# A change to a kernel

A Trainium2 kernel in raw Bass. Each change is traced through the code before it is run; then its result is given, and at the end why.

## The inputs

From the reference program:

~~~python
kernel_name = 'mk_gnn_resnorm_d1_gnn_r8_1375a5'
_drawn_inputs = setup_inputs
def setup_inputs(seed: int=0):
    np.random.seed(seed)
    _w = jnp.asarray
    def _rec_inputs():
        import jax
        import jax.numpy as jnp
        _gk = jax.random.key(seed)
        x = -0.000202 + 1 * jax.random.normal(jax.random.fold_in(_gk, 1), (6250, 128), jnp.float32)
        _s = jax.random.randint(jax.random.fold_in(_gk, 2), (50000,), 0, 6250, jnp.int32)
        _d = jax.random.randint(jax.random.fold_in(_gk, 3), (50000,), 0, 6250, jnp.int32)
        _loop = jnp.arange(6250, dtype=jnp.int32)
        src = jnp.concatenate([_s, _d, _loop])
        dst = jnp.concatenate([_d, _s, _loop])
        _o = jnp.argsort(dst, stable=True)
        src = src[_o]
        dst = dst[_o]
        edge_type_40 = jax.random.randint(jax.random.fold_in(_gk, 13), (106250,), 0, 40, jnp.int32)
        return (x, src, dst, edge_type_40)
    x, src, dst, edge_type_40 = _rec_inputs()
    def _L0_gnn_setup():
        import jax, jax.numpy as jnp
        import numpy as np
        N, E, D, R = (6250, 200000, 128, 40)
        DIFFUSION_STEPS = 1
        key = jax.random.key(seed)
        ks = jax.random.split(key, 8)
        return {'h': jax.random.normal(ks[0], (N, D), dtype=jnp.float32), 'rFeatures': jax.random.normal(ks[1], (R, D), dtype=jnp.float32), 'relation_weights': jax.random.normal(ks[2], (R, D, D), dtype=jnp.float32) * (1.0 / np.sqrt(D)), 'loop_weight': jax.random.normal(ks[3], (D, D), dtype=jnp.float32) * (1.0 / np.sqrt(D)), 'norm': jax.random.uniform(ks[4], (N, 1), dtype=jnp.float32), 'edge_src': jax.random.randint(ks[5], (E,), 0, N, dtype=jnp.int32), 'edge_dst': jax.random.randint(ks[6], (E,), 0, N, dtype=jnp.int32), 'edge_type': jax.random.randint(ks[7], (E,), 0, R, dtype=jnp.int32)}
    _L0_gnn_all = _L0_gnn_setup()
    _L0_gnn_in = {k: v for k, v in _L0_gnn_all.items() if k in ('rFeatures', 'relation_weights', 'loop_weight')}
    del _L0_gnn_all
    return {'x': x, 'src': src, 'dst': dst, 'edge_type_40': edge_type_40, 'L0_gnn_rFeatures': _L0_gnn_in['rFeatures'], 'L0_gnn_relation_weights': _L0_gnn_in['relation_weights'], 'L0_gnn_loop_weight': _L0_gnn_in['loop_weight']}
def setup_inputs(seed=0):
    import zlib
    import numpy as np
    out = dict(_drawn_inputs(seed))
    spreads = {}
    factors = {}
    for name, (base, spread) in spreads.items():
        noise = np.random.default_rng([zlib.crc32(name.encode()), seed]).standard_normal(out[name].shape)
        drawn = base * np.exp(spread * noise) if base else spread * noise
        out[name] = jnp.asarray(drawn.astype(out[name].dtype))
    for name, factor in factors.items():
        out[name] = (out[name] * factor).astype(out[name].dtype)
    return out
~~~

## The kernel

This version passes the check below. Parts that the changes do not touch are left out, as marked.

~~~python
from contextlib import ExitStack
import concourse.bass as bass
from concourse import mybir
ALU = mybir.AluOpType
AX = mybir.AxisListType
F32 = mybir.dt.float32
BF16 = mybir.dt.bfloat16
FP16 = mybir.dt.float16
I32 = mybir.dt.int32
F32R = mybir.dt.float32r
P = 128
N, E, D, R = 6250, 106250, 128, 40
EPS = 1e-05
BANK = 512
BLOCK = P
BLOCKS = -(-N // BLOCK)
LAST_ROWS = N - (BLOCKS - 1) * BLOCK
TPB = 17
TILES = BLOCKS * TPB
FULL = E // P
REST = E - FULL * P
assert TILES * P >= E
WIN = 12
COLS = R + 1
SEGS = 4
SEG = BLOCK + WIN
AHEAD = 5
COLS_T = TILES + TPB
POS = 20
POS_LOAD = 4
ROUND_SHIFT = 10
ROUND_MULT = -(-(1 << ROUND_SHIFT) // SEGS)
assert all(b * ROUND_MULT >> ROUND_SHIFT == b // SEGS for b in range(BLOCKS + 1))
HOTS = 9
HALF = 8
HALVES = [range(0, HALF), range(HALF, TPB)]
BANKS = 6
REUSE = 5
assert AHEAD >= REUSE
PAIR = 2
assert HALF % PAIR == 0
SAFE = 10
SUMS_FROM = 13
SUMS_LATE = 12
LAST_LATE = 8
LAST_SUMS_FROM = 11
LAST_SHARE = 3
FIN_LAST_AT = 10
FIN_AT, DEG_AT = 8, 16
LN_STEPS = 9
W_LOAD = 5
W_LOADS = R // W_LOAD + 1
CHECKS = 7
CLEARS = range(0, 1), range(1, 2)
USED = -(-E // P)
RAW = 2 * TPB
GROUPS = -(-TPB // 2)
HIGH_AHEAD = 4
LOW_AHEAD = 3
LAST = BLOCKS - 1
FREE_W = 25
PLAIN_BLOCKS = 5
PLAIN = PLAIN_BLOCKS * TPB
X_PARTS = 125
X_ROWS = N // X_PARTS
STAGE = 5
STAGES = X_ROWS // STAGE
assert X_PARTS * STAGE * STAGES == N
STAGE_AT = {0: (2, 5, 8, 11, 14), 1: (2, 5, 8, 11)}
STAGED_FIRST = 1
G_NODES = 448
G_CHUNKS = BLOCKS * BLOCK // G_NODES
G_RELS = 4
G_GROUPS = R // G_RELS
G_SETUP = 2
G_STEPS = 3 + R + 3 * G_CHUNKS
assert G_CHUNKS * G_NODES == BLOCKS * BLOCK and G_GROUPS * G_RELS == R
PARTS = 2
assert STAGED_FIRST + sum(len(v) for v in STAGE_AT.values()) == STAGES and PLAIN_BLOCKS >= 4
assert USED > LAST * TPB + SUMS_FROM and R % W_LOAD == 0 and FREE_W % W_LOAD == 0
def bank_of(k):
    return k % BANKS
assert all(bank_of(k) != bank_of(n % TPB) for k in range(TPB) for n in range(k + 1, k + REUSE))
def hot_of(k):
    return HOTS - 1 if k == TPB - 1 else k % (HOTS - 1)
def build(nc, x, src_main, src_rest, dst_main, dst_rest, type_main, type_rest, r_features, relation_w, loop_w, out):
    with ExitStack() as ctx:
        x_parts = nc.dram_tensor("x_parts", [N, PARTS * D], F32, kind="Internal").ap()
        def sb(name, shape, dt):
            return ctx.enter_context(nc.sbuf_tensor(name, shape, dt))
        def psum(name, shape, dt=F32):
            return ctx.enter_context(nc.psum_tensor(name, shape, dt))
        def sem(name):
            return ctx.enter_context(nc.semaphore(name))
        w = sb("w", [P, COLS, D], F32)
        loop = sb("loop", [P, D], F32)
        ident = sb("ident", [P, P], F32)
        ones = sb("ones", [P, P], F32)
# ... lines 99 to 106 left out
        def pieces(flat):
            at = 0
            while True:
                cols = yield (flat[:, at - cols:at] if at else None)
                at += cols
                assert at <= flat.shape[1]
        def pieces_in(flat):
            made = pieces(flat)
            next(made)
            return made.send
# ... lines 117 to 120 left out
        after = piece(TILES)
# ... lines 122 to 133 left out
        rows = sb("rows", [P, TPB, PARTS, D], F32R)
        x_in = sb("x_in", [X_PARTS, STAGE, D], F32)
        x_out = sb("x_out", [X_PARTS, 2, STAGE, PARTS, D], F32R)
        hot = sb("hot", [P, HOTS, R * WIN], F32R)
        hot_node = sb("hot_node", [P, TPB, WIN], BF16)
        hot_type = sb("hot_type", [P, TPB, P], BF16)
        cnt_last = sb("cnt_last", [P, LAST_ROWS], F32)
        agg_sb = sb("agg_sb", [P, BLOCK], F32)
        cnt_sb = sb("cnt_sb", [P, BLOCK], F32)
        deg = sb("deg", [P, 1], F32)
        deg_root = sb("deg_root", [P, 1], F32)
        var_eps = sb("var_eps", [P, 1], F32)
        var_root = sb("var_root", [P, 1], F32)
        norm = sb("norm", [P, 1], F32)
        h_sb = sb("h_sb", [P, D], F32)
        x_blk = sb("x_blk", [P, D], F32)
        y_sb = sb("y_sb", [P, D], F32)
        y_sum = sb("y_sum", [P, 1], F32)
        y_mid = sb("y_mid", [P, D], F32)
        rstd = sb("rstd", [P, 1], F32)
        out_sb = sb("out_sb", [P, D], F32)
        banks = [psum(f"win_ps{b}", [P, BANK]) for b in range(BANKS)]
        win_ps = [b[:, 0:COLS * WIN].rearrange("p (r n) -> p r n", n=WIN) for b in banks]
        agg_ps = psum("agg_ps", [P, BLOCK])
        fin_ps = psum("fin_ps", [P, D + 1])
        last_agg_ps = banks[3][:, 0:LAST_ROWS]
        last_fin_ps = banks[4][:, 0:D + 1]
        g_prod_ps = banks[5]
        g_turn_ps, g_agg_ps, g_cnt_ps = (
            banks[b][:, 0:n] for b, n in ((2, P), (3, G_NODES), (4, G_NODES)))
        broken_ps = fin_ps[0:1, 0:CHECKS]
        lo_ps = banks[0:2]
        edges_loaded = sem("edges_loaded")
        first_src_loaded = sem("first_src_loaded")
        src_loaded = sem("src_loaded")
        heads_loaded = sem("heads_loaded")
        w_loaded = sem("w_loaded")
# ... lines 171 to 200 left out
        hot_ready = sem("hot_ready")
        tile_done = sem("tile_done")
        copied = sem("copied")
        added = sem("added")
        merged = sem("merged")
        cleared = sem("cleared")
        sums_done = sem("sums_done")
        agg_ready = sem("agg_ready")
        fin_done = sem("fin_done")
        ln = sem("ln")
        rooted = sem("rooted")
        x_blk_loaded = sem("x_blk_loaded")
        stored = sem("stored")
        last_counted = sem("last_counted")
        def at_least(eng, s, v):
            if not isinstance(v, int) or v > 0:
                eng.wait_ge(s, v)
        def known(i, low):
            return not isinstance(i, int) or i >= low
        def known_less(i, high):
            return not isinstance(i, int) or i < high
        def seg_start(eng, block):
            if isinstance(block, int):
                return block % SEGS * SEG
            return eng.snap((block % SEGS) * SEG, min_val=0, max_val=(SEGS - 1) * SEG)
        def clear_ring(copy, segs):
            for s in segs:
                copy(ring[:, :, s * SEG:s * SEG + WIN], zeros[:])
                ins = copy(ring[:, :, s * SEG + BLOCK:(s + 1) * SEG], zeros[:])
            ins.then_inc(ring_zero, 1)
        def tiles_of(i):
            return min(TPB, USED - i * TPB) if isinstance(i, int) else TPB
        def group_of(t):
            return t // TPB * GROUPS + t % TPB // 2
        def pair_ahead(i, k, by):
            j = k // 2 + by
            return (i, j) if j < GROUPS else (i + 1, j - GROUPS)
        def stage_of(i, k):
            return STAGED_FIRST + sum(len(STAGE_AT[b]) for b in range(i)) + STAGE_AT[i].index(k)
        def pair_rows(i, j):
            n = min(2 * j + 2, tiles_of(i)) - 2 * j
            at = slice(2 * j, 2 * j + n)
            if isinstance(i, int):
                start = i % 2 * TPB + 2 * j
                return at, raw[:, start:start + n]
            start = (i % 2) * TPB + 2 * j
            return at, raw[:, bass.ds(start, n)]
        def window(eng, regs, i, k):
            if k % POS_LOAD == 0:
                n = min(POS_LOAD, TPB - k)
                at = i * POS + k
                eng.load(regs[k:k + n], pos[0:1, at:at + n] if isinstance(i, int) else pos[0:1, bass.ds(at, n)])
            return eng.snap(regs[k], min_val=0, max_val=SEGS * SEG - WIN)
        def path(eng, in_order, in_general):
            eng.wait_ge(path_known, 1)
            which = eng.alloc_register(f"path_{eng.engine.name}")
            eng.load(which, general[0:1, 0:1])
            with eng.If_eq(which, 0):
                in_order()
            with eng.Else():
                in_general()
        def g_tiles(tile):
            def loop_on(eng):
                tile(0)
                with eng.Fori(1, TILES) as t:
                    tile(t)
            return loop_on
        def column(t):
            return slice(t, t + 1) if isinstance(t, int) else bass.ds(t, 1)
        def nodes(c):
            return slice(c * BLOCK, (c + 1) * BLOCK) if isinstance(c, int) else bass.ds(c * BLOCK, BLOCK)
        def g_finish(eng, step):
            step(3, False, False, False, True)
            with eng.Fori(4, BLOCKS + 1) as i:
                step(i, False, False, False, True)
            for i in range(BLOCKS + 1, BLOCKS + 3):
                step(i, False, False, False, True)
# ... lines 278 to 290 left out
            def stage_load(n):
                sp.dma_start(x_in[:], x_v[:, n * STAGE:(n + 1) * STAGE]).then_inc(stage_loaded, 16)
# ... lines 293 to 306 left out
            def in_order():
                for n in range(STAGES):
                    sp.wait_ge(stage_low, n + 1)
                    if n + 1 < STAGES:
                        stage_load(n + 1)
                    sp.dma_start(parts_v[:, n * STAGE:(n + 1) * STAGE], x_out[:, n % 2].bitcast(F32)).then_inc(
                        staged[n % 2], 16)
            def g_load(t):
                if not isinstance(t, int):
                    sp.wait_ge(g_step, t * G_STEPS + G_SETUP)
                sp.dma_start(g_src[:], src[:, column(t)]).then_inc(g_idx, 16)
            path(sp, in_order, lambda: g_tiles(g_load)(sp))
        @block.gpsimd
        def _(pool):
# ... lines 321 to 333 left out
            def gather(t):
# ... lines 335 to 338 left out
                if t >= PLAIN:
                    if t == PLAIN:
                        for h in range(2):
                            pool.wait_ge(staged[h], len(range(h, STAGES, 2)) * 16)
                    pool.wait_ge(tile_done, t - TPB + 1)
                    pool.indirect_dma_start(
# ... lines 345 to 354 left out
            def in_order():
                pool.wait_ge(src_loaded, 2 * 16)
                for t in range(TPB, USED):
                    gather(t)
            def g_gather():
                pool.indirect_dma_start(g_rows, None, x, bass.IndirectOffsetOnAxis(ap=g_src[:], axis=0)).then_inc(
                    g_gathered, 16)
            def in_general():
                for k in range(TPB):
                    pool.wait_ge(gathered[k], 16)
                pool.wait_ge(g_step, G_SETUP)
                pool.wait_ge(g_idx, 16)
                g_gather()
                want, then = (pool.alloc_register(f"g_want{n}") for n in range(2))
                pool.reg_mov(then, 2 * 16)
                with pool.Fori(1, TILES):
                    pool.reg_mov(want, then)
                    pool.wait_ge(g_idx, want)
                    pool.reg_add(then, want, 16)
                    g_gather()
            path(pool, in_order, in_general)
        @block.scalar
        def _(act):
# ... lines 378 to 387 left out
            def stage_high_part(n):
                act.wait_ge(stage_loaded, (n + 1) * 16)
                if n >= 2:
                    act.wait_ge(staged[n % 2], n // 2 * 16)
                nc.scalar.copy(x_out[:, n % 2, :, 0], x_in[:]).then_inc(stage_high, 1)
            def high(i, j):
                at, whole = pair_rows(i, j)
                for k in range(at.start, at.stop):
                    act.wait_ge(gathered[k], (i + 1) * 16)
                nc.scalar.copy(rows[:, at, 0], whole).then_inc(high_done, 1)
            regs = [act.alloc_register(f"act_pos{k}") for k in range(TPB)]
            def step(i, tiles, sums, late, fin):
                if tiles and isinstance(i, int):
                    act.wait_ge(pos_ready, 16)
                for k in range(TPB):
                    if tiles and k < tiles_of(i):
                        t = i * TPB + k
                        if k % 2 == 0:
                            ahead, j = pair_ahead(i, k, HIGH_AHEAD)
                            if isinstance(ahead, int) and ahead < PLAIN_BLOCKS:
                                high(ahead, j)
                        if k == 0:
                            if isinstance(i, int) and i == 0:
                                act.wait_ge(ring_zero, len(CLEARS))
                            if known(i, 1):
                                act.wait_ge(cleared, i)
                        if isinstance(i, int) and k in STAGE_AT.get(i, ()):
                            stage_high_part(stage_of(i, k))
                        start = window(act, regs, i, k)
                        act.wait_ge(tile_done, t + 1)
                        at_least(act, copied, t)
                        nc.scalar.copy(ring[:, :, bass.ds(start + 1, WIN - 1)],
                                       win_ps[bank_of(k)][:, :, 1:WIN]).then_inc(copied, 1)
                    if late and k == 8:
                        c = i - 2
                        if known(i, 3):
                            act.wait_ge(merged, i - 2)
                        at_least(act, fin_done, c)
                        if not tiles or not known(i, 3):
                            act.wait_ge(copied, min(i * TPB, USED))
                            act.wait_ge(added, min(i * TPB, USED))
                        s = seg_start(act, c)
                        nc.scalar.copy(cnt_sb[:], ring[:, R, bass.ds(s, BLOCK)] if not isinstance(s, int) else
                                       ring[:, R, s:s + BLOCK]).then_inc(agg_ready, 1)
                    if late and k == (SUMS_LATE - 1 if known_less(i, LAST) else LAST_LATE):
                        act.wait_ge(sums_done, i - 1)
                        nc.scalar.copy(agg_sb[:], agg_ps[:]).then_inc(agg_ready, 1)
                    if fin:
                        c = i - 3
                        if k == 5:
                            act.wait_ge(ln, c * LN_STEPS + 1)
                            nc.scalar.sqrt(deg_root[:], deg[:]).then_inc(rooted, 1)
                        if k == 10 and known_less(i, BLOCKS + 2):
                            act.wait_ge(ln, c * LN_STEPS + 4)
                            nxt = x[(c + 1) * P:min((c + 2) * P, N), :] if isinstance(c, int) else x[
                                bass.ds((c + 1) * P, P), :]
                            act.dma_start(x_blk[0:nxt.shape[0], :], nxt).then_inc(x_blk_loaded, 16)
                        if k == 12:
                            act.wait_ge(ln, c * LN_STEPS + 7)
                            nc.scalar.sqrt(var_root[:], var_eps[:]).then_inc(rooted, 1)
                        if k == 16:
                            act.wait_ge(ln, (c + 1) * LN_STEPS)
                            to = out[c * P:min((c + 1) * P, N), :] if isinstance(c, int) else out[bass.ds(c * P, P), :]
                            act.dma_start(to, out_sb[0:to.shape[0], :]).then_inc(stored, 16)
            def g_turn(t):
                act.wait_ge(g_turned, t + 1)
                nc.scalar.copy(g_rows_t, g_turn_ps).then_inc(g_copied, 1)
            def g_finish_step(i, tiles, sums, late, fin):
                c = i - 3
                act.wait_ge(g_step, G_SETUP + TILES * G_STEPS)
                at_least(act, fin_done, c)
                nc.scalar.copy(cnt_sb[:], g_cnt[:, nodes(c)]).then_inc(agg_ready, 1)
                act.wait_ge(sums_done, c + 1)
                nc.scalar.copy(agg_sb[:], agg_ps[:]).then_inc(agg_ready, 1)
                step(i, tiles, sums, late, fin)
            def in_general():
                g_tiles(g_turn)(act)
                g_finish(act, g_finish_step)
            def root_of_degree(c):
                act.wait_ge(ln, c * LN_STEPS + 1)
                nc.scalar.sqrt(deg_root[:], deg[:]).then_inc(rooted, 1)
            def next_x(c):
                n = min(P, N - (c + 1) * P)
                act.wait_ge(ln, c * LN_STEPS + 4)
                act.dma_start(x_blk[0:n, :], x[(c + 1) * P:(c + 1) * P + n, :]).then_inc(x_blk_loaded, 16)
            def root_and_store(c):
                n = min(P, N - c * P)
                act.wait_ge(ln, c * LN_STEPS + 7)
                nc.scalar.sqrt(var_root[:], var_eps[:]).then_inc(rooted, 1)
                act.wait_ge(ln, (c + 1) * LN_STEPS)
                act.dma_start(out[c * P:c * P + n, :], out_sb[0:n, :]).then_inc(stored, 16)
            def drain():
                s = seg_start(act, LAST - 1)
                act.wait_ge(merged, LAST - 1)
                act.wait_ge(fin_done, LAST - 1)
                nc.scalar.copy(cnt_sb[:], ring[:, R, s:s + BLOCK]).then_inc(agg_ready, 1)
                root_of_degree(LAST - 2)
                act.wait_ge(merged, LAST)
                s = seg_start(act, LAST)
                nc.scalar.copy(cnt_last[:], ring[:, R, s:s + LAST_ROWS]).then_inc(agg_ready, 1)
                next_x(LAST - 2)
                root_and_store(LAST - 2)
                act.wait_ge(sums_done, LAST)
                nc.scalar.copy(agg_sb[:], agg_ps[:]).then_inc(agg_ready, 1)
                root_of_degree(LAST - 1)
                next_x(LAST - 1)
                root_and_store(LAST - 1)
                root_of_degree(LAST)
                act.wait_ge(sums_done, LAST + 1)
                nc.scalar.copy(agg_sb[:, 0:LAST_ROWS], last_agg_ps).then_inc(agg_ready, 1)
                root_and_store(LAST)
            def in_order():
                for n in range(STAGED_FIRST):
                    stage_high_part(n)
                for j in range(HIGH_AHEAD):
                    high(0, j)
                run(act, step)
                drain()
# ... lines 506 to 508 left out
        def _(dve):
            done = [0]
            def chain(ins):
                done[0] += 1
                ins.then_inc(meta, 1)
                dve.wait_ge(meta, done[0])
            nc.vector.memset(zeros[:], 0.0).then_inc(zeros_done, 1)
            nc.vector.memset(hot_type[:, :, R:], 0.0).then_inc(types_padded, 1)
            dve.wait_ge(iota_done, 1)
            nc.vector.tensor_copy(iota[:], iota_i)
# ... lines 519 to 549 left out
            for n, (op, limit) in enumerate(((ALU.is_lt, 0), (ALU.is_gt, 0), (ALU.is_gt, WIN - 1), (ALU.is_gt, WIN - 1),
                                             (ALU.is_gt, 1), (ALU.is_lt, -1), (ALU.is_lt, 0))):
                ins = nc.vector.tensor_scalar(broken[:, n:n + 1], worst[:, n:n + 1], float(limit), None, op)
            ins.then_inc(broken_done, 1)
            dve.wait_ge(broken_summed, 1)
            chain(nc.vector.reduce_sum(broken_sum[:], broken_ps, AX.X))
# ... lines 556 to 560 left out
            nc.vector.scalar_tensor_tensor(out=pos_2d[:, tiles], in0=rounds[:, tiles], scalar=-float(SEGS * SEG),
                                           in1=head_off[:, tiles], op0=ALU.mult, op1=ALU.add).then_inc(pos_done, 1)
            dve.wait_ge(const_done, 2)
            dve.wait_ge(loop_loaded, 16)
            nc.vector.tensor_tensor(loop[:], loop[:], ident[:], ALU.add).then_inc(loop_done, 1)
            regs = [dve.alloc_register(f"dve_pos{k}") for k in range(TPB)]
            def stage_low_part(n):
                dve.wait_ge(stage_high, n + 1)
                nc.vector.tensor_tensor(x_out[:, n % 2, :, 1], x_in[:], x_out[:, n % 2, :, 0].bitcast(F32),
                                        ALU.subtract).then_inc(stage_low, 1)
            def low(i, j):
                at, whole = pair_rows(i, j)
                dve.wait_ge(high_done, i * GROUPS + j + 1)
                nc.vector.tensor_tensor(rows[:, at, 1], whole, rows[:, at, 0].bitcast(F32), ALU.subtract).then_inc(low_done, 1)
            def one_hot(t, buffer):
                nc.vector.tensor_scalar(hot[:, buffer], iota[:], key_f[:, column(t)], None, ALU.is_equal).then_inc(
                    hot_ready, 1)
            def one_hot_types(i, h):
                ks, t = HALVES[h], i * TPB + HALVES[h][0]
                n = len(ks)
                ts = slice(t, t + n) if isinstance(t, int) else bass.ds(t, n)
                at = slice(ks[0], ks[0] + n)
                nc.vector.tensor_tensor(
                    hot_node[:, at], iota[:, 0:WIN].unsqueeze(1).to_broadcast([P, n, WIN]),
                    rel_f[:, ts].unsqueeze(2).to_broadcast([P, n, WIN]), ALU.is_equal)
                nc.vector.tensor_tensor(
                    hot_type[:, at, 0:R], iota[:, 0:R].unsqueeze(1).to_broadcast([P, n, R]),
                    typ_f[:, ts].unsqueeze(2).to_broadcast([P, n, R]), ALU.is_equal).then_inc(types_ready, 1)
            def finish(c, k, ps=fin_ps, n=P):
                if k == 3:
                    if ps is fin_ps:
                        dve.wait_ge(fin_done, c + 1)
                    else:
                        dve.wait_ge(last_counted, 1)
                    nc.vector.tensor_scalar(deg[0:n], ps[0:n, D:D + 1], 1.0, None, ALU.max).then_inc(ln, 1)
                if k == 6:
                    dve.wait_ge(rooted, 2 * c + 1)
                    nc.vector.reciprocal(norm[:], deg_root[:]).then_inc(ln, 1)
                if k == 7:
                    dve.wait_ge(ln, c * LN_STEPS + 2)
                    if ps is not fin_ps:
                        dve.wait_ge(fin_done, c + 1)
                    nc.vector.tensor_scalar(h_sb[0:n], ps[0:n, 0:D], norm[0:n], 0.0, ALU.mult, ALU.max).then_inc(ln, 1)
                if k == 8:
                    dve.wait_ge(ln, c * LN_STEPS + 3)
                    dve.wait_ge(x_blk_loaded, (c + 1) * 16)
                    nc.vector.tensor_tensor(y_sb[:], h_sb[:], x_blk[:], ALU.add).then_inc(ln, 1)
                if k == 9:
                    dve.wait_ge(ln, c * LN_STEPS + 4)
                    nc.vector.reduce_sum(y_sum[:], y_sb[:], AX.X).then_inc(ln, 1)
                if k == 10:
                    dve.wait_ge(ln, c * LN_STEPS + 5)
                    nc.vector.tensor_scalar(y_mid[:], y_sb[:], float(D), y_sum[:], ALU.mult, ALU.subtract).then_inc(ln, 1)
                if k == 11:
                    dve.wait_ge(ln, c * LN_STEPS + 6)
                    nc.vector.tensor_tensor_reduce(out=h_sb[:], in0=y_mid[:], in1=y_mid[:], scale=1.0 / D ** 3, scalar=EPS,
                                                   op0=ALU.mult, op1=ALU.add, accum_out=var_eps[:]).then_inc(ln, 1)
                if k == 13:
                    dve.wait_ge(rooted, 2 * c + 2)
                    nc.vector.reciprocal(rstd[:], var_root[:]).then_inc(ln, 1)
                if k == 14:
                    dve.wait_ge(ln, c * LN_STEPS + 8)
                    at_least(dve, stored, c * 16)
                    nc.vector.tensor_scalar(out_sb[:], y_mid[:], rstd[:], 1.0 / D, ALU.mult, ALU.mult).then_inc(ln, 1)
            def merge(i, tiles):
                dve.wait_ge(added, i * TPB + SAFE if tiles else USED)
                if not tiles:
                    dve.wait_ge(copied, USED)
                head, tail = seg_start(dve, i - 1), seg_start(dve, i - 2)
                nc.vector.tensor_tensor(
                    ring[:, :, bass.ds(head, WIN)], ring[:, :, bass.ds(head, WIN)],
                    ring[:, :, bass.ds(tail + BLOCK, WIN)], ALU.add).then_inc(merged, 1)
            def clear(i):
                if known(i, 2):
                    dve.wait_ge(merged, i - 1)
                    dve.wait_ge(sums_done, i - 1)
                    dve.wait_ge(agg_ready, 2 * (i - 2) + 1)
                old = seg_start(dve, i - 2)
                nc.vector.tensor_copy(ring[:, :, bass.ds(old, WIN)], zeros[:])
                nc.vector.tensor_copy(ring[:, :, bass.ds(old + BLOCK, WIN)], zeros[:]).then_inc(cleared, 1)
            def step(i, tiles, sums, late, fin):
                c = i - 3
                for k in range(TPB):
                    if sums and known(i, 2) and k == SAFE:
                        merge(i, tiles)
                    if tiles and k < tiles_of(i):
                        t = i * TPB + k
                        if k % 2 == 0:
                            ahead, j = pair_ahead(i, k, LOW_AHEAD)
                            if isinstance(ahead, int) and ahead < PLAIN_BLOCKS:
                                low(ahead, j)
                        if k == 4:
                            one_hot_types(i, 1)
                        if k == 14 and known_less(i, LAST):
                            clear(i)
                        if k == 13 and known_less(i, LAST):
                            one_hot_types(i + 1, 0)
                        if known_less(t + AHEAD, USED):
                            one_hot(t + AHEAD, hot_of((k + AHEAD) % TPB))
                        if isinstance(i, int) and k in STAGE_AT.get(i, ()):
                            stage_low_part(stage_of(i, k))
                        start = window(dve, regs, i, k)
                        dve.wait_ge(copied, t + 1)
                        at_least(dve, added, t)
                        if k == 0 and known(i, 1):
                            dve.wait_ge(cleared, i)
                        a = ring[:, :, bass.ds(start, 1)]
                        nc.vector.tensor_tensor(a, a, win_ps[bank_of(k)][:, :, 0:1], ALU.add).then_inc(added, 1)
                    if fin:
                        finish(c, k)
            def drain():
                merge(LAST + 1, False)
                for c in range(LAST - 2, LAST):
                    for k in range(TPB):
                        finish(c, k)
                for k in range(TPB):
                    finish(LAST, k, last_fin_ps, LAST_ROWS)
            def in_order():
                one_hot_types(0, 0)
                for t in range(AHEAD):
                    one_hot(t, hot_of(t))
                for n in range(STAGED_FIRST):
                    stage_low_part(n)
                for j in range(LOW_AHEAD):
                    low(0, j)
                dve.wait_ge(pos_ready, 16)
                dve.wait_ge(ring_zero, len(CLEARS))
                run(dve, step)
                drain()
            def g_tile(t):
                n = [t * G_STEPS + G_SETUP]
                def then(ins):
                    n[0] = n[0] + 1
                    ins.then_inc(g_step, 1)
                    dve.wait_ge(g_step, n[0])
                then(nc.vector.tensor_scalar(g_mask, iota[:, 0:R], typ_f[:, column(t)], None, ALU.is_equal))
# ... lines 697 to 714 left out
            def in_general():
                dve.wait_ge(stage_loaded, 16)
                dve.wait_ge(pos_ready, 16)
                dve.wait_ge(ring_zero, len(CLEARS))
                nc.vector.memset(g_agg, 0.0).then_inc(g_step, 1)
                nc.vector.memset(g_cnt, 0.0).then_inc(g_step, 1)
                dve.wait_ge(g_step, G_SETUP)
                g_tiles(g_tile)(dve)
                g_finish(dve, step)
            path(dve, in_order, in_general)
        @block.tensor
        def _(pe):
# ... lines 727 to 729 left out
            for b in range(2):
                ins = nc.tensor.matmul(lo_ps[b][:, 0:half], ones[0:1, :], dst_f[0:1, b * half:(b + 1) * half],
                                       start=True, stop=True)
            ins.then_inc(lo_spread, 1)
            pe.wait_ge(broken_done, 1)
            nc.tensor.matmul(broken_ps, ones[:, 0:1], broken[:], start=True, stop=True).then_inc(broken_summed, 1)
            pe.wait_ge(types_padded, 1)
            def tile(i, k):
                t = i * TPB + k
                if k % PAIR == 0:
                    if k in (0, HALF):
                        pe.wait_ge(types_ready, 2 * i + 1 + k // HALF)
                    pair = range(k, min(k + PAIR, tiles_of(i)))
                    last = i * TPB + pair[-1]
                    if known(last, REUSE):
                        pe.wait_ge(added, last - REUSE + 1)
                    else:
                        pe.wait_ge(hot_ready, last + 1)
                    for n in pair:
                        nc.tensor.matmul(banks[bank_of(n)][:, R * WIN:COLS * WIN], hot_type[:, n], hot_node[:, n],
                                         start=True, stop=True)
                if not known_less(i, PLAIN_BLOCKS) or not isinstance(i, int):
                    pe.wait_ge(gathered[k], (i + 1) * 16)
                elif k % 2 == 0:
                    pe.wait_ge(low_done, i * GROUPS + k // 2 + 1)
                for part in range(PARTS):
                    ins = nc.tensor.matmul(banks[bank_of(k)][:, 0:R * WIN], rows[:, k, part, :], hot[:, hot_of(k)],
                                           start=False, stop=(part == PARTS - 1), skip_group_check=True)
                ins.then_inc(tile_done, 1)
            slots = TPB - SUMS_FROM + SUMS_LATE
            late_from = COLS * (TPB - SUMS_FROM) // slots
            def relations(rs, seg):
                for r in rs:
                    ins = nc.tensor.matmul(agg_ps[:], w[:, r, :], ring[:, r, bass.ds(seg, BLOCK)], start=(r == 0),
                                           stop=(r == COLS - 1))
                if COLS - 1 in rs:
                    ins.then_inc(sums_done, 1)
            def slot(n):
                return range(COLS * n // slots, COLS * (n + 1) // slots)
            def late_slot(n):
                left = COLS - late_from
                return range(late_from + left * n // LAST_LATE, late_from + left * (n + 1) // LAST_LATE)
            def finish_sums(c):
                pe.wait_ge(agg_ready, 2 * (c + 1))
                at_least(pe, ln, (c - 1) * LN_STEPS + 3)
                if isinstance(c, int) and c == 0:
                    pe.wait_ge(loop_done, 1)
                nc.tensor.matmul(fin_ps[:, D:D + 1], cnt_sb[:], ones[:, 0:1], start=True, stop=True)
                nc.tensor.matmul(fin_ps[:, 0:D], agg_sb[:], loop[:], start=True, stop=True).then_inc(fin_done, 1)
            def step(i, tiles, sums, late, fin):
                if late:
                    last_seg = seg_start(pe, i - 2)
                if sums:
                    seg = seg_start(pe, i - 1)
                for k in range(TPB):
                    if tiles and k < tiles_of(i):
                        tile(i, k)
                    if fin and k == 2:
                        finish_sums(i - 3)
                    if known_less(i, LAST):
                        if late and k < SUMS_LATE:
                            relations(slot(TPB - SUMS_FROM + k), last_seg)
                        if sums and k == SUMS_FROM:
                            sums_from(i)
                        if sums and k >= SUMS_FROM:
                            relations(slot(k - SUMS_FROM), seg)
                    elif tiles:
                        if k < LAST_LATE:
                            relations(late_slot(k), last_seg)
                        if k == FIN_LAST_AT:
                            finish_sums(i - 2)
                        if k == LAST_SUMS_FROM:
                            sums_from(i)
                        if LAST_SUMS_FROM <= k < tiles_of(i):
                            at = (k - LAST_SUMS_FROM) * LAST_SHARE
                            relations(range(at, at + LAST_SHARE), seg)
            def sums_from(i):
                if known(i, 2):
                    pe.wait_ge(merged, i - 1)
                else:
                    pe.wait_ge(added, i * TPB + SAFE)
                    pe.wait_ge(w_loaded, W_LOADS * 16)
                at_least(pe, agg_ready, 2 * (i - 1))
            def drain():
                done = (tiles_of(LAST) - LAST_SUMS_FROM) * LAST_SHARE
                relations(range(done, COLS), seg_start(pe, LAST - 1))
                seg = seg_start(pe, LAST)
                pe.wait_ge(merged, LAST)
                for r in range(COLS):
                    if r == FIN_AT:
                        pe.wait_ge(agg_ready, 2 * LAST + 1)
                        finish_sums(LAST - 1)
                    if r == DEG_AT:
                        nc.tensor.matmul(last_fin_ps[0:LAST_ROWS, D:D + 1], cnt_last[:], ones[:, 0:1], start=True,
                                         stop=True).then_inc(last_counted, 1)
                    ins = nc.tensor.matmul(last_agg_ps, w[:, r, :], ring[:, r, seg:seg + LAST_ROWS], start=(r == 0),
                                           stop=(r == COLS - 1))
                ins.then_inc(sums_done, 1)
                pe.wait_ge(agg_ready, 2 * LAST + 2)
                nc.tensor.matmul(last_fin_ps[0:LAST_ROWS, 0:D], agg_sb[:, 0:LAST_ROWS], loop[:], start=True,
                                 stop=True).then_inc(fin_done, 1)
            def g_tile(t):
                pe.wait_ge(g_gathered, (t + 1) * 16)
                nc.tensor.transpose(g_turn_ps, g_rows, ident[:]).then_inc(g_turned, 1)
                pe.wait_ge(g_copied, t + 1)
                for j in range(G_GROUPS):
                    at_least(pe, g_step, t * G_STEPS + G_SETUP + 3 + j * G_RELS)
                    nc.tensor.matmul(g_prod_ps[:], g_rows_t,
                                     w[:, j * G_RELS:(j + 1) * G_RELS, :].rearrange("p r f -> p (r f)"),
                                     start=True, stop=True).then_inc(g_products, 1)
                for q in range(G_CHUNKS):
                    pe.wait_ge(g_step, t * G_STEPS + G_SETUP + 3 + R + 3 * q + 1)
                    nc.tensor.matmul(g_agg_ps, g_msg, g_hot, start=True, stop=True)
                    nc.tensor.matmul(g_cnt_ps, g_type, g_hot, start=True, stop=True).then_inc(g_parts, 1)
            def g_finish_step(i, tiles, sums, late, fin):
                c = i - 3
                pe.wait_ge(g_step, G_SETUP + TILES * G_STEPS)
                at_least(pe, agg_ready, 2 * c)
                nc.tensor.matmul(agg_ps[:], w[:, R, :], g_cnt[:, nodes(c)], start=True, stop=False)
                nc.tensor.matmul(agg_ps[:], ident[:], g_agg[:, nodes(c)], start=False, stop=True).then_inc(sums_done, 1)
                step(i, tiles, sums, late, fin)
            def in_general():
                pe.wait_ge(w_loaded, W_LOADS * 16)
                g_tiles(g_tile)(pe)
                g_finish(pe, g_finish_step)
            def in_order():
                run(pe, step)
                drain()
            path(pe, in_order, in_general)
def run(eng, step):
    for i in range(BLOCKS):
        step(i, True, i >= 1, i >= 2, i >= 3)
_OUT = (N, D)
def kernel(x, src, dst, edge_type_40, L0_gnn_rFeatures, L0_gnn_relation_weights, L0_gnn_loop_weight):
# ... lines 864 to 875 left out
    args = [nc.dram_tensor(k, a.shape, mybir.dt.from_np(a.dtype), kind="ExternalInput").ap() for k, a in arrays.items()]
    out = nc.dram_tensor("out", _OUT, F32, kind="ExternalOutput").ap()
# ... lines 878 to 881 left out
~~~

## The check

Each version is built for the chip and then run in the instruction-level simulator with its race detector on. The run must end, and the outputs must be finite and agree with the reference within bounds. A version can fail by a data race, a semaphore race, a deadlock, NaN or inf, wrong values, a read of memory that it has not written, or a refusal by the build. The simulator fills memory that was never written with NaN and refuses most reads of bytes that still belong to an earlier tile.

## Change 1, to the kernel above

~~~diff
--- before.py
+++ after.py
@@ -24,19 +24,18 @@
 COLS = R + 1
 SEGS = 4
 SEG = BLOCK + WIN
-AHEAD = 5
+AHEAD = 7
 COLS_T = TILES + TPB
 POS = 20
 POS_LOAD = 4
 ROUND_SHIFT = 10
 ROUND_MULT = -(-(1 << ROUND_SHIFT) // SEGS)
 assert all(b * ROUND_MULT >> ROUND_SHIFT == b // SEGS for b in range(BLOCKS + 1))
-HOTS = 9
+HOTS = 8
 HALF = 8
 HALVES = [range(0, HALF), range(HALF, TPB)]
-BANKS = 6
-REUSE = 5
-assert AHEAD >= REUSE
+BANKS = 7
+assert AHEAD >= BANKS and HOTS > AHEAD
 PAIR = 2
 assert HALF % PAIR == 0
 SAFE = 10
@@ -45,7 +44,7 @@
 LAST_LATE = 8
 LAST_SUMS_FROM = 11
 LAST_SHARE = 3
-FIN_LAST_AT = 10
+FIN_TILE, FIN_LAST_TILE = 3, 11
 FIN_AT, DEG_AT = 8, 16
 LN_STEPS = 9
 W_LOAD = 5
@@ -78,11 +77,21 @@
 PARTS = 2
 assert STAGED_FIRST + sum(len(v) for v in STAGE_AT.values()) == STAGES and PLAIN_BLOCKS >= 4
 assert USED > LAST * TPB + SUMS_FROM and R % W_LOAD == 0 and FREE_W % W_LOAD == 0
-def bank_of(k):
-    return k % BANKS
-assert all(bank_of(k) != bank_of(n % TPB) for k in range(TPB) for n in range(k + 1, k + REUSE))
-def hot_of(k):
-    return HOTS - 1 if k == TPB - 1 else k % (HOTS - 1)
+def bank_users():
+    users = []
+    for t in range(USED):
+        i, k = divmod(t, TPB)
+        users.append(("tile", t))
+        if k == FIN_TILE and i >= 3:
+            users.append(("fin", i - 3))
+        if k == FIN_LAST_TILE and i == LAST:
+            users.append(("fin", LAST - 2))
+    return users + [("fin", LAST - 1)]
+USERS = bank_users()
+BANK_OF = {user: n % BANKS for n, user in enumerate(USERS)}
+LAST_USER = {user: USERS[n - BANKS] for n, user in enumerate(USERS) if n >= BANKS}
+def bank_of(t):
+    return BANK_OF["tile", t]
 def build(nc, x, src_main, src_rest, dst_main, dst_rest, type_main, type_rest, r_features, relation_w, loop_w, out):
     with ExitStack() as ctx:
         x_parts = nc.dram_tensor("x_parts", [N, PARTS * D], F32, kind="Internal").ap()
@@ -145,6 +154,7 @@
         var_eps = sb("var_eps", [P, 1], F32)
         var_root = sb("var_root", [P, 1], F32)
         norm = sb("norm", [P, 1], F32)
+        fin_sb = sb("fin_sb", [P, D + 1], F32)
         h_sb = sb("h_sb", [P, D], F32)
         x_blk = sb("x_blk", [P, D], F32)
         y_sb = sb("y_sb", [P, D], F32)
@@ -154,14 +164,17 @@
         out_sb = sb("out_sb", [P, D], F32)
         banks = [psum(f"win_ps{b}", [P, BANK]) for b in range(BANKS)]
         win_ps = [b[:, 0:COLS * WIN].rearrange("p (r n) -> p r n", n=WIN) for b in banks]
+        def fin_ps(c):
+            return banks[BANK_OF["fin", c]][:, 0:D + 1]
         agg_ps = psum("agg_ps", [P, BLOCK])
-        fin_ps = psum("fin_ps", [P, D + 1])
-        last_agg_ps = banks[3][:, 0:LAST_ROWS]
-        last_fin_ps = banks[4][:, 0:D + 1]
+        free_banks = [b for b in range(BANKS) if b != BANK_OF["fin", LAST - 1]]
+        last_agg_ps = banks[free_banks[0]][:, 0:LAST_ROWS]
+        last_fin_ps = banks[free_banks[1]][:, 0:D + 1]
         g_prod_ps = banks[5]
         g_turn_ps, g_agg_ps, g_cnt_ps = (
             banks[b][:, 0:n] for b, n in ((2, P), (3, G_NODES), (4, G_NODES)))
-        broken_ps = fin_ps[0:1, 0:CHECKS]
+        g_fin_ps = banks[6][:, 0:D + 1]
+        broken_ps = banks[2][0:1, 0:CHECKS]
         lo_ps = banks[0:2]
         edges_loaded = sem("edges_loaded")
         first_src_loaded = sem("first_src_loaded")
@@ -207,6 +220,7 @@
         sums_done = sem("sums_done")
         agg_ready = sem("agg_ready")
         fin_done = sem("fin_done")
+        fin_copied = sem("fin_copied")
         ln = sem("ln")
         rooted = sem("rooted")
         x_blk_loaded = sem("x_blk_loaded")
@@ -417,7 +431,11 @@
                         act.wait_ge(tile_done, t + 1)
                         at_least(act, copied, t)
                         nc.scalar.copy(ring[:, :, bass.ds(start + 1, WIN - 1)],
-                                       win_ps[bank_of(k)][:, :, 1:WIN]).then_inc(copied, 1)
+                                       win_ps[bank_of(t)][:, :, 1:WIN]).then_inc(copied, 1)
+                    if fin and tiles and k == FIN_TILE:
+                        copy_fin(i - 3, fin_ps(i - 3))
+                    if fin and tiles and not known_less(i, LAST) and k == FIN_LAST_TILE:
+                        copy_fin(LAST - 2, fin_ps(LAST - 2))
                     if late and k == 8:
                         c = i - 2
                         if known(i, 3):
@@ -449,6 +467,10 @@
                             act.wait_ge(ln, (c + 1) * LN_STEPS)
                             to = out[c * P:min((c + 1) * P, N), :] if isinstance(c, int) else out[bass.ds(c * P, P), :]
                             act.dma_start(to, out_sb[0:to.shape[0], :]).then_inc(stored, 16)
+            def copy_fin(c, ps):
+                act.wait_ge(fin_done, c + 1)
+                at_least(act, ln, (c - 1) * LN_STEPS + 3)
+                nc.scalar.copy(fin_sb[:], ps).then_inc(fin_copied, 1)
             def g_turn(t):
                 act.wait_ge(g_turned, t + 1)
                 nc.scalar.copy(g_rows_t, g_turn_ps).then_inc(g_copied, 1)
@@ -459,6 +481,7 @@
                 nc.scalar.copy(cnt_sb[:], g_cnt[:, nodes(c)]).then_inc(agg_ready, 1)
                 act.wait_ge(sums_done, c + 1)
                 nc.scalar.copy(agg_sb[:], agg_ps[:]).then_inc(agg_ready, 1)
+                copy_fin(c, g_fin_ps)
                 step(i, tiles, sums, late, fin)
             def in_general():
                 g_tiles(g_turn)(act)
@@ -489,6 +512,7 @@
                 root_and_store(LAST - 2)
                 act.wait_ge(sums_done, LAST)
                 nc.scalar.copy(agg_sb[:], agg_ps[:]).then_inc(agg_ready, 1)
+                copy_fin(LAST - 1, fin_ps(LAST - 1))
                 root_of_degree(LAST - 1)
                 next_x(LAST - 1)
                 root_and_store(LAST - 1)
@@ -586,10 +610,10 @@
                 nc.vector.tensor_tensor(
                     hot_type[:, at, 0:R], iota[:, 0:R].unsqueeze(1).to_broadcast([P, n, R]),
                     typ_f[:, ts].unsqueeze(2).to_broadcast([P, n, R]), ALU.is_equal).then_inc(types_ready, 1)
-            def finish(c, k, ps=fin_ps, n=P):
-                if k == 3:
-                    if ps is fin_ps:
-                        dve.wait_ge(fin_done, c + 1)
+            def finish(c, k, ps=fin_sb, n=P):
+                if k == 4:
+                    if ps is fin_sb:
+                        dve.wait_ge(fin_copied, c + 1)
                     else:
                         dve.wait_ge(last_counted, 1)
                     nc.vector.tensor_scalar(deg[0:n], ps[0:n, D:D + 1], 1.0, None, ALU.max).then_inc(ln, 1)
@@ -598,7 +622,7 @@
                     nc.vector.reciprocal(norm[:], deg_root[:]).then_inc(ln, 1)
                 if k == 7:
                     dve.wait_ge(ln, c * LN_STEPS + 2)
-                    if ps is not fin_ps:
+                    if ps is not fin_sb:
                         dve.wait_ge(fin_done, c + 1)
                     nc.vector.tensor_scalar(h_sb[0:n], ps[0:n, 0:D], norm[0:n], 0.0, ALU.mult, ALU.max).then_inc(ln, 1)
                 if k == 8:
@@ -656,7 +680,7 @@
                         if k == 13 and known_less(i, LAST):
                             one_hot_types(i + 1, 0)
                         if known_less(t + AHEAD, USED):
-                            one_hot(t + AHEAD, hot_of((k + AHEAD) % TPB))
+                            one_hot(t + AHEAD, (t + AHEAD) % HOTS)
                         if isinstance(i, int) and k in STAGE_AT.get(i, ()):
                             stage_low_part(stage_of(i, k))
                         start = window(dve, regs, i, k)
@@ -665,7 +689,7 @@
                         if k == 0 and known(i, 1):
                             dve.wait_ge(cleared, i)
                         a = ring[:, :, bass.ds(start, 1)]
-                        nc.vector.tensor_tensor(a, a, win_ps[bank_of(k)][:, :, 0:1], ALU.add).then_inc(added, 1)
+                        nc.vector.tensor_tensor(a, a, win_ps[bank_of(t)][:, :, 0:1], ALU.add).then_inc(added, 1)
                     if fin:
                         finish(c, k)
             def drain():
@@ -678,7 +702,7 @@
             def in_order():
                 one_hot_types(0, 0)
                 for t in range(AHEAD):
-                    one_hot(t, hot_of(t))
+                    one_hot(t, t % HOTS)
                 for n in range(STAGED_FIRST):
                     stage_low_part(n)
                 for j in range(LOW_AHEAD):
@@ -739,21 +763,21 @@
                 if k % PAIR == 0:
                     if k in (0, HALF):
                         pe.wait_ge(types_ready, 2 * i + 1 + k // HALF)
-                    pair = range(k, min(k + PAIR, tiles_of(i)))
-                    last = i * TPB + pair[-1]
-                    if known(last, REUSE):
-                        pe.wait_ge(added, last - REUSE + 1)
-                    else:
-                        pe.wait_ge(hot_ready, last + 1)
+                    pair = range(t, i * TPB + min(k + PAIR, tiles_of(i)))
+                    before = [LAST_USER["tile", n] for n in pair if ("tile", n) in LAST_USER]
+                    if len(before) < len(pair):
+                        pe.wait_ge(hot_ready, pair[-1] + 1)
+                    at_least(pe, added, max([n + 1 for user, n in before if user == "tile"], default=0))
+                    at_least(pe, fin_copied, max([c + 1 for user, c in before if user == "fin"], default=0))
                     for n in pair:
-                        nc.tensor.matmul(banks[bank_of(n)][:, R * WIN:COLS * WIN], hot_type[:, n], hot_node[:, n],
-                                         start=True, stop=True)
+                        nc.tensor.matmul(banks[bank_of(n)][:, R * WIN:COLS * WIN], hot_type[:, n % TPB],
+                                         hot_node[:, n % TPB], start=True, stop=True)
                 if not known_less(i, PLAIN_BLOCKS) or not isinstance(i, int):
                     pe.wait_ge(gathered[k], (i + 1) * 16)
                 elif k % 2 == 0:
                     pe.wait_ge(low_done, i * GROUPS + k // 2 + 1)
                 for part in range(PARTS):
-                    ins = nc.tensor.matmul(banks[bank_of(k)][:, 0:R * WIN], rows[:, k, part, :], hot[:, hot_of(k)],
+                    ins = nc.tensor.matmul(banks[bank_of(t)][:, 0:R * WIN], rows[:, k, part, :], hot[:, t % HOTS],
                                            start=False, stop=(part == PARTS - 1), skip_group_check=True)
                 ins.then_inc(tile_done, 1)
             slots = TPB - SUMS_FROM + SUMS_LATE
@@ -769,13 +793,18 @@
             def late_slot(n):
                 left = COLS - late_from
                 return range(late_from + left * n // LAST_LATE, late_from + left * (n + 1) // LAST_LATE)
-            def finish_sums(c):
+            def finish_sums(c, ps):
                 pe.wait_ge(agg_ready, 2 * (c + 1))
-                at_least(pe, ln, (c - 1) * LN_STEPS + 3)
+                if ps is g_fin_ps:
+                    at_least(pe, fin_copied, c)
+                else:
+                    kind, n = LAST_USER["fin", c]
+                    assert kind == "tile"
+                    pe.wait_ge(added, n + 1)
                 if isinstance(c, int) and c == 0:
                     pe.wait_ge(loop_done, 1)
-                nc.tensor.matmul(fin_ps[:, D:D + 1], cnt_sb[:], ones[:, 0:1], start=True, stop=True)
-                nc.tensor.matmul(fin_ps[:, 0:D], agg_sb[:], loop[:], start=True, stop=True).then_inc(fin_done, 1)
+                nc.tensor.matmul(ps[:, D:D + 1], cnt_sb[:], ones[:, 0:1], start=True, stop=True)
+                nc.tensor.matmul(ps[:, 0:D], agg_sb[:], loop[:], start=True, stop=True).then_inc(fin_done, 1)
             def step(i, tiles, sums, late, fin):
                 if late:
                     last_seg = seg_start(pe, i - 2)
@@ -784,8 +813,8 @@
                 for k in range(TPB):
                     if tiles and k < tiles_of(i):
                         tile(i, k)
-                    if fin and k == 2:
-                        finish_sums(i - 3)
+                    if fin and k == FIN_TILE:
+                        finish_sums(i - 3, fin_ps(i - 3) if tiles else g_fin_ps)
                     if known_less(i, LAST):
                         if late and k < SUMS_LATE:
                             relations(slot(TPB - SUMS_FROM + k), last_seg)
@@ -796,8 +825,8 @@
                     elif tiles:
                         if k < LAST_LATE:
                             relations(late_slot(k), last_seg)
-                        if k == FIN_LAST_AT:
-                            finish_sums(i - 2)
+                        if k == FIN_LAST_TILE:
+                            finish_sums(i - 2, fin_ps(i - 2))
                         if k == LAST_SUMS_FROM:
                             sums_from(i)
                         if LAST_SUMS_FROM <= k < tiles_of(i):
@@ -818,7 +847,7 @@
                 for r in range(COLS):
                     if r == FIN_AT:
                         pe.wait_ge(agg_ready, 2 * LAST + 1)
-                        finish_sums(LAST - 1)
+                        finish_sums(LAST - 1, fin_ps(LAST - 1))
                     if r == DEG_AT:
                         nc.tensor.matmul(last_fin_ps[0:LAST_ROWS, D:D + 1], cnt_last[:], ones[:, 0:1], start=True,
                                          stop=True).then_inc(last_counted, 1)
~~~

### Trace

1. The hunks in order.
- Constants: `AHEAD` 5→7, `HOTS` 9→8, `BANKS` 6→7. `REUSE` is gone, and `FIN_TILE`=3 and `FIN_LAST_TILE`=11 are new.
- `bank_of(k)` becomes a static list `USERS` of tiles and fins, with `BANK_OF` and `LAST_USER`.
- `fin_sb` [P,129] is a new SBUF tensor.
- PSUM: `fin_ps` becomes a function over the banks. `last_agg_ps`, `last_fin_ps`, `g_fin_ps` (bank 6) and `broken_ps` (bank 2) are remapped.
- Semaphore `fin_copied` is new.
- ACT: `copy_fin` runs at k=3, at k=11 of the last block, in `drain` and in the general path.
- DVE: `finish` reads `fin_sb`, with deg at k=4. The hot buffer is t % 8.
- PE: tile pairs wait by `LAST_USER`. `finish_sums(c, ps)` waits on `added` or `fin_copied` in place of `ln`.

2. Sizes. BLOCKS=49, LAST=48, LAST_ROWS=106, USED=831, TILES=833, and `tiles_of(48)`=15 (t=816..830). PSUM was 6+agg+fin = 8 banks and is now 7+agg = 8. SBUF loses 480·4=1920 B and gains 516 B. The asserts hold: 7>=7 and 8>7.

3. User list. Index equals t up to tile 54 (i=3, k=3), and fin 0 has index 55, bank 6. Blocks 3..48 give fins 0..45. Fin 46 follows tile 827 (i=48, k=11) at index 874. Tiles 828, 829 and 830 are 875..877, and fin 47 is 878, bank 878%7=3. PE issues in the same order: the pair (2,3) is opened at k=2, the fin comes after tile 3, and the pair (4,5) after it. For fin 46 the pair (10,11) comes first. No pair opens a bank ahead of a fin that precedes it in the list.

4. Are tile banks released before reuse? Plain pair (t, t+1): last users are t-7 and t-6, so the wait is `added` ≥ t-5. Pair (4,5) after a fin: with t at k=4 and the fin at index f, indices f-6 and f-5 are tiles t-6 and t-5, so `added` ≥ t-4. Pair (10,11): tile 10 has index f+7, whose last user is the fin, so `fin_copied` ≥ c+1. Tile 11's last user is tile 4, so `added` ≥ t-5. DVE's add waits `copied`, so `added` covers ACT's read of the same bank. Only ACT reads a fin bank, so `fin_copied` is enough there.

5. Is `hot` written before PE reads it, when `hot_ready` is waited on only early? Pairs at 0, 2 and 4 have no last user and wait `hot_ready` 2, 4, 6, with seven made in the prologue. Pair (6,7) has one last user and waits `hot_ready` 8, incremented by DVE's step 0 before its add. Pair (8,9) waits `added` ≥ 3, and step 2 wrote hot 9 before that add. In general step t-6 writes hot t+1 and its add makes `added` = t-5, which every pair waits for. The single tile k=16 waits `added` ≥ t-6, and step t-7 wrote its hot. Pair (10,11) still holds `added` ≥ t-5 through tile 11. The Trainium skill's VectorE queue is strict FIFO (TensorE page, queue depths), so the hot write precedes the add on that queue.

6. Is a hot buffer overwritten while PE reads it? DVE step t writes (t+7)%8=(t-1)%8. The add of t-1 waited `copied` ≥ t, and ACT's copy of t-1 waited `tile_done` ≥ t. At t=0 buffer 7 is fresh. This closes with no slack left, but it closes.

7. `hot_type` and `hot_node` use n % TPB, equal to the old k. DVE writes slots 8..16 at k=4 and slots 0..7 of the next block at k=13. The adds before those points cover the old readers, and PE still waits `types_ready` at k=0 and 8.

8. Accumulation flags. Each tile opens its bank with the type matmul `start=True` on columns 480..491. Parts 0 and 1 follow with `start=False`: overwrite, then add. Fin matmuls leave set bits behind, but the next tile's start clears the whole bank. The two fin matmuls each start and stop on disjoint columns, and the PSUM page says a start clears bits and keeps data. All 129 columns are therefore valid for ACT.

9. What did the removed `ln` wait in `finish_sums` protect? DVE's read of the old `fin_ps`. That read is now of `fin_sb`, and the wait moves to `copy_fin`: `at_least(act, ln, (c - 1) * LN_STEPS + 3)`, after both DVE reads of c-1 (deg is ln +1, h is ln +3). PE's bank guard for fin c is tile k=14 of the preceding block (f-7). For fin 46 it is index 867, tile 5, and for fin 47 index 871, tile 9. All are tiles, so the assert holds.

10. Deadlock in a middle step i? PE's fin at k=3 needs `agg_ready` 2(c+1), made by ACT in step i-1 at k=8 and 11. ACT at k=3 waits `fin_done`, and PE gets there needing only older work (adds, `types_ready`, `gathered` or `low_done`). DVE at k=4 adds tile 4, then waits `fin_copied`, which ACT issued before its copy of tile 4. ACT at k=5 waits ln +1, made by DVE at k=4. PE's pair (10,11) needs the ACT copy from k=3. No cycle forms.

11. Last block. At k=8 ACT makes cnt 46 and agg 46 (`agg_ready`=94), after PE's late slots k<8 raise `sums_done` to 47. PE at k=11 waits 94 and `added` for tile 5. ACT's `copy_fin(46)` waits ln 45·9+3, reached by DVE at k=7. `sums_from(48)` wants 94 and merged 47, and DVE merges at k=10.

12. Drain. ACT order is cnt 47 (95), cnt_last (96), store of 46, agg 47 (97), `copy_fin(47)`. PE at r=8 waits 97, writes bank 3 and raises `fin_done` to 48. DVE's `finish(47, 4)` waits `fin_copied` 48. `last_agg_ps` is bank 0 (last used by tile 828) and `last_fin_ps` bank 1 (829). PE waits merged 48, which follows `added` and `copied` at USED. Could DVE's deg read of bank 1 collide with PE's final matmul there? That matmul waits `agg_ready` 98, and ACT makes it only after `root_of_degree(LAST)` has waited for the deg read.

13. `broken_ps` in bank 2: the reader is the chained `reduce_sum`, before any one-hot. The pair (2,3) waits `hot_ready` 4, and the general path's transpose waits `path_known` and `g_gathered`. The setting of `path_known` and some setup lines are left out, so no claim is made for them. `lo_ps` stays in banks 0 and 1.

14. General path. `tiles` is False, so PE picks `g_fin_ps` and the identity test selects `at_least(pe, fin_copied, c)`. ACT does cnt, agg, `copy_fin(c, g_fin_ps)`, then `step`, whose own copies need `tiles` or `late`, both False here. DVE waits `fin_copied` c+1. Bank 6 is apart from banks 2..5. Register values use the same forms of expression that `ln` used. `fin_ps(i - 3)` is not evaluated there.

15. Operands: ACT reads fp32 PSUM and writes SBUF. DVE now takes both h inputs from SBUF at partition 0, so the different-quadrant hang cannot arise. `fin_sb` is written in full before each read, and `copy_fin` is bound before its first call.

16. Weighing. No fault was found. The riskiest new access is the one-hot write into buffer (t-1)%8, closed by `dve.wait_ge(copied, t + 1)` of the previous tile. Next is the fin in a shared bank, closed by `at_least(pe, fin_copied, ...)`. What remains is the left-out setup lines. The forecast is a pass.

Verdict before the run: it passes the check (chance of passing: 91 in 100).

### Result

The version passed the check. It also gave the right result on a Trainium2 chip.

## Why change 1 passed

A near version failed with a data race:

~~~text
PsumBankConflict: PSUM bank conflict (core 0): PE WRITE(win_ps0) and the earlier Activation READ(win_ps0) both use PSUM bank 0, partitions 0-31, and nothing orders them: the earlier instruction is Activation instruction #15 and engine PE is only synchronized with Activation instructions through #13.
Prior Instruction I-4335 : ACT TensorCopy out=[dt.float32@ring_set:R[Activation_tmp_4340][[22960, 128], [560, 41], [1, 11]]] in=[dt.float32@win_ps0_set+1:[[512, 128], [12, 41], [1, 11]]]  update:S[copied]++1
[cut]
~~~

From that version to this one:

~~~diff
--- before.py
+++ after.py
@@ -766,11 +766,8 @@
                     pair = range(t, i * TPB + min(k + PAIR, tiles_of(i)))
                     before = [LAST_USER["tile", n] for n in pair if ("tile", n) in LAST_USER]
-                    if len(before) == len(pair):
-                        pe.wait_ge(added, max(n + 1 for kind, n in before if kind == "tile"))
-                    else:
+                    if len(before) < len(pair):
                         pe.wait_ge(hot_ready, pair[-1] + 1)
-                    for kind, c in before:
-                        if kind == "fin":
-                            pe.wait_ge(fin_copied, c + 1)
+                    at_least(pe, added, max([n + 1 for user, n in before if user == "tile"], default=0))
+                    at_least(pe, fin_copied, max([c + 1 for user, c in before if user == "fin"], default=0))
                     for n in pair:
                         nc.tensor.matmul(banks[bank_of(n)][:, R * WIN:COLS * WIN], hot_type[:, n % TPB],
~~~

The place most easily broken is the first reuse of a bank. With `BANKS = 7`, tile 7 takes bank 0 from tile 0, but tile 6 has no earlier user, so the pair (6,7) has one entry in `before`.

The near version waited on `added` only when `len(before) == len(pair)`. For this pair it waited only for `hot_ready` 8. DVE raises that in step 0, before its `dve.wait_ge(copied, t + 1)`, so it implies nothing about ACT's copy of tile 0.

The message shows this: a PE write of `win_ps0` against an ACT read with 41 by 11 elements starting at column 1, the shape of the `win_ps[...][:, :, 1:WIN]` copy. It names no tiles; tile 7 against tile 0 is the likely pair, since no other pair is partly filled.

Here `at_least(pe, added, max([n + 1 ...], default=0))` stands outside the `if`, giving `added` ≥ 1. DVE's add of tile 0 follows `copied` ≥ 1, so both readers are finished.

The deciding rule comes from the message and the PSUM page: two engines on one bank and quadrant must be ordered. Later pairs have full lists, and fin banks are guarded by `fin_copied`.

The trace in hindsight. The forecast was right. Step 4 decided it: "the wait is `added` ≥ t-5" gives 1 for the pair (6,7), exactly the wait the near version lacked. Step 5 singled out that pair but spoke only of its `hot` data, not of its bank.

Step 15 is false in "DVE now takes both h inputs from SBUF": for block 48, `finish` is given `last_fin_ps`, so `in0` is still in PSUM and only `norm` is in SBUF. The quadrant conclusion stands.

The recounted indices 55, 874 and 878, the guards at k=14, 5 and 9, and `agg_ready` 94 to 98 agree with the code. Step 13 left the setup lines open. The pass settles that doubt for the path the test inputs take; the other path is not run by those inputs.

To carry over. When a rotation of PSUM banks is deepened and waits are issued per group, check the first group in which only some members reuse a bank. It needs both the fresh inputs and the old bank's readers waited for, by one wait or by two.
